# Cross-attention block and sign-constrained FFN with layernorms and residuals

A Trainium2 kernel in Tile, and a series of changes to it. Each change is traced through the code, then its result is given.

The kernel handles 16 batches in eight groups of two. TensorE does the projections (those of Q after group 0 and of the output by seven-product block schemes that accumulate in PSUM), the 32 attention heads and the FFN; VectorE does the statistics, softmax maxima and most of the projections' reads from PSUM, ScalarE the exponentials and copies, and the sync queue most of the loads. A Python object `Stream` decides the issue order under `tc.manual_schedule()`: generators in `queue` yield estimated microseconds, and events set with `stream.later` fire once `stream.now` reaches their time. Each group runs four attention windows, one per batch and half of the heads, and between their steps the stream issues the queued work of the previous and the next group. Tile adds the semaphores and gives each tag's tiles a fixed number of slots.

## The reference

~~~python
import numpy as np
import jax
import jax.numpy as jnp
def _softmax(x, axis=-1):
    return jax.nn.softmax(x, axis=axis)
def _gelu(x):
    return jax.nn.gelu(x, approximate=True)
def _silu(x):
    return jax.nn.silu(x)
def _sigmoid(x):
    return jax.nn.sigmoid(x)
def _layernorm(x, axis=-1, eps=1e-05):
    m = jnp.mean(x, axis=axis, keepdims=True)
    v = jnp.var(x, axis=axis, keepdims=True)
    return (x - m) / jnp.sqrt(v + eps)
def _scatter_add(tgt, idx, src, axis=0):
    return tgt.at[idx].add(src)
def _segment_sum(src, seg, n):
    return jax.ops.segment_sum(src, seg, n)
kernel_name = 'mk_xattn_ffn_d1_seqx_r4_00892d'
def setup_inputs(seed: int=0):
    np.random.seed(seed)
    _w = jnp.asarray
    def _rec_inputs():
        import jax
        import jax.numpy as jnp
        _rk = jax.random.key(seed)
        x = -0.0003929 + 0.9999 * jax.random.normal(jax.random.fold_in(_rk, 1), (16, 128, 1024), jnp.float32)
        _lenS = 128 - jax.random.randint(jax.random.fold_in(_rk, 7), (16,), 0, max(1, 128 // 4) + 1, jnp.int32)
        _lenS2 = 128 - jax.random.randint(jax.random.fold_in(_rk, 8), (16,), 0, max(1, 128 // 4) + 1, jnp.int32)
        _ctx_4096P = jax.random.normal(jax.random.fold_in(_rk, 11), (16, 16, 1024), jnp.float32)
        _ctx_4096c = jax.random.dirichlet(jax.random.fold_in(_rk, 511), 0.3 * jnp.ones((16,), jnp.float32), (16, 128))
        _ctx_4096t = jnp.einsum('bsk,bkd->bsd', _ctx_4096c, _ctx_4096P)
        _ctx_4096t = _ctx_4096t * jax.lax.rsqrt(jnp.mean(jnp.square(_ctx_4096t)) + 1e-12) * 0.953939
        ctx_4096 = 2.81802e-05 + 1.00001 * (_ctx_4096t + 0.3 * jax.random.normal(jax.random.fold_in(_rk, 611), (16, 128, 1024), jnp.float32))
        return (x, ctx_4096)
    x, ctx_4096 = _rec_inputs()
    def _L0_xattn_setup():
        import jax, jax.numpy as jnp
        import numpy as np
        EMBED = 1024
        NUM_Q = 32
        NUM_KV = 8
        GROUPS = NUM_Q // NUM_KV
        HEAD_DIM = EMBED // NUM_Q
        KV_DIM = HEAD_DIM * NUM_KV
        key = jax.random.key(seed)
        ks = jax.random.split(key, 12)
        B, S = (2, 512)
        s = 0.02
        return {'query': jax.random.normal(ks[0], (B, S, EMBED), jnp.float32), 'key': jax.random.normal(ks[1], (B, S, EMBED), jnp.float32), 'value': jax.random.normal(ks[2], (B, S, EMBED), jnp.float32), 'Wq': jax.random.normal(ks[3], (EMBED, EMBED), jnp.float32) * s, 'bq': jnp.zeros((EMBED,), jnp.float32), 'Wk': jax.random.normal(ks[4], (EMBED, KV_DIM), jnp.float32) * s, 'bk': jnp.zeros((KV_DIM,), jnp.float32), 'Wv': jax.random.normal(ks[5], (EMBED, KV_DIM), jnp.float32) * s, 'bv': jnp.zeros((KV_DIM,), jnp.float32), 'Wo': jax.random.normal(ks[6], (EMBED, EMBED), jnp.float32) * s, 'bo': jnp.zeros((EMBED,), jnp.float32)}
    _L0_xattn_all = _L0_xattn_setup()
    _L0_xattn_in = {k: v for k, v in _L0_xattn_all.items() if k in ('Wq', 'bq', 'Wk', 'bk', 'Wv', 'bv', 'Wo', 'bo')}
    del _L0_xattn_all
    def _L0_ffn_setup():
        import jax, jax.numpy as jnp
        import numpy as np
        import math
        P = 0.8
        key = jax.random.key(seed)
        k1, k2 = jax.random.split(key)
        B, S, IN_DIM, FEATURES = (4, 512, 1024, 1024)
        x = jax.random.normal(k1, (B, S, IN_DIM), dtype=jnp.float32)
        kernel = jax.random.bernoulli(k2, 0.1, (IN_DIM, FEATURES))
        scale = jnp.asarray(1.0 / math.sqrt(IN_DIM), dtype=jnp.float32)
        return {'x': x, 'kernel': kernel, 'scale': scale}
    _L0_ffn_all = _L0_ffn_setup()
    _L0_ffn_in = {k: v for k, v in _L0_ffn_all.items() if k in ('kernel', 'scale')}
    del _L0_ffn_all
    return {'x': x, 'ctx_4096': ctx_4096, 'L0_xattn_Wq': _L0_xattn_in['Wq'], 'L0_xattn_bq': _L0_xattn_in['bq'], 'L0_xattn_Wk': _L0_xattn_in['Wk'], 'L0_xattn_bk': _L0_xattn_in['bk'], 'L0_xattn_Wv': _L0_xattn_in['Wv'], 'L0_xattn_bv': _L0_xattn_in['bv'], 'L0_xattn_Wo': _L0_xattn_in['Wo'], 'L0_xattn_bo': _L0_xattn_in['bo'], 'L0_ffn_kernel': _L0_ffn_in['kernel'], 'L0_ffn_scale': _L0_ffn_in['scale']}
def reference(x, ctx_4096, L0_xattn_Wq, L0_xattn_bq, L0_xattn_Wk, L0_xattn_bk, L0_xattn_Wv, L0_xattn_bv, L0_xattn_Wo, L0_xattn_bo, L0_ffn_kernel, L0_ffn_scale):
    import jax
    import jax.numpy as jnp
    def _L0_xattn_ref(query, key, value, Wq, bq, Wk, bk, Wv, bv, Wo, bo):
        import jax, jax.numpy as jnp
        import numpy as np
        EMBED = 1024
        NUM_Q = 32
        NUM_KV = 8
        GROUPS = NUM_Q // NUM_KV
        HEAD_DIM = EMBED // NUM_Q
        KV_DIM = HEAD_DIM * NUM_KV
        B, S, _ = query.shape
        Q = query @ Wq + bq
        K = key @ Wk + bk
        V = value @ Wv + bv
        Q = Q.reshape(B, S, NUM_KV, GROUPS, HEAD_DIM).transpose(0, 2, 3, 1, 4)
        K = K.reshape(B, S, NUM_KV, HEAD_DIM).transpose(0, 2, 1, 3)
        V = V.reshape(B, S, NUM_KV, HEAD_DIM).transpose(0, 2, 1, 3)
        scale = 1.0 / jnp.sqrt(jnp.asarray(HEAD_DIM, query.dtype))
        scores = jnp.einsum('bhgqd,bhkd->bhgqk', Q, K) * scale
        w = jax.nn.softmax(scores, axis=-1)
        y = jnp.einsum('bhgqk,bhkd->bhgqd', w, V)
        y = y.transpose(0, 3, 1, 2, 4).reshape(B, S, EMBED)
        return y @ Wo + bo
    def _L0_ffn_ref(x, kernel, scale):
        import jax, jax.numpy as jnp
        import numpy as np
        import math
        P = 0.8
        in_dim = x.shape[-1]
        num_excitatory = round(in_dim * P)
        x_exc = x[..., :num_excitatory]
        x_inh = x[..., num_excitatory:]
        x_ei = jnp.concatenate([x_exc, -P / (1.0 - P) * x_inh], axis=-1)
        out = jnp.einsum('bsi,if->bsf', x_ei, kernel.astype(x_ei.dtype))
        return scale * out
    x = x + _L0_xattn_ref(_layernorm(x, axis=-1), ctx_4096, ctx_4096, L0_xattn_Wq, L0_xattn_bq, L0_xattn_Wk, L0_xattn_bk, L0_xattn_Wv, L0_xattn_bv, L0_xattn_Wo, L0_xattn_bo)
    x = x + _L0_ffn_ref(_layernorm(x, axis=-1), L0_ffn_kernel, L0_ffn_scale)
    return x
_drawn_inputs = setup_inputs
def setup_inputs(seed=0):
    import zlib
    import numpy as np
    out = dict(_drawn_inputs(seed))
    spreads = {'L0_xattn_bq': (0.0, 0.8),
     'L0_xattn_bk': (0.0, 0.8),
     'L0_xattn_bv': (0.0, 0.1),
     'L0_xattn_bo': (0.0, 0.1)}
    factors = {}
    for name, (base, spread) in spreads.items():
        noise = np.random.default_rng([zlib.crc32(name.encode()), seed]).standard_normal(out[name].shape)
        drawn = base * np.exp(spread * noise) if base else spread * noise
        out[name] = jnp.asarray(drawn.astype(out[name].dtype))
    for name, factor in factors.items():
        out[name] = (out[name] * factor).astype(out[name].dtype)
    return out
~~~

## The kernel

This version passes the check below.

~~~python
import math
from contextlib import ExitStack
import concourse.bass as bass
import concourse.tile as tile
from concourse import mybir
from concourse.masks import make_identity
from concourse._compat import with_exitstack
FP = mybir.dt.float32
FR = mybir.dt.float32r
U8 = mybir.dt.uint8
AF = mybir.ActivationFunctionType
ALU = mybir.AluOpType
AX = mybir.AxisListType
PSUM = bass.MemoryType.PSUM
P = 128
EPS = 1e-5
FRACTION_EXC = 0.8
class Stream:
    def __init__(self):
        self.queue, self.events, self.now, self.n = [], [], 0.0, 0
    def add(self, *gens):
        self.queue.extend(gens)
    def later(self, us, fn):
        self.n += 1
        self.events.append((self.now + us, self.n, fn))
    def fire(self):
        event = min(self.events)
        self.events.remove(event)
        self.now += event[2]() or 0.0
    def piece(self):
        while self.queue:
            try:
                self.now += next(self.queue[0])
                return True
            except StopIteration:
                self.queue.pop(0)
        return False
    def run(self, until, keep=lambda: False):
        while self.now < until or keep():
            while self.events and min(self.events)[0] <= self.now:
                self.fire()
            if not self.piece():
                if not self.events:
                    return
                self.fire()
    def drain(self):
        while self.queue or self.events:
            self.run(self.now + 1.0)
def mixed(dense, light, skip=0, every=1):
    for n, us in enumerate(dense):
        yield us
        if n >= skip and (n - skip) % every == 0:
            yield next(light, 0.0)
    yield from light
def once(fn, *args):
    fn(*args)
    yield 0.0
@with_exitstack
def kernel_body(
    ctx: ExitStack,
    tc: tile.TileContext,
    x: bass.AP,
    key_value: bass.AP,
    Wq: bass.AP,
    bq: bass.AP,
    Wk: bass.AP,
    bk: bass.AP,
    Wv: bass.AP,
    bv: bass.AP,
    Wo: bass.AP,
    bo: bass.AP,
    ffn_w: bass.AP,
    ffn_scale: bass.AP,
    out: bass.AP,
):
    nc = tc.nc
    B, S, D = x.shape
    KV = Wk.shape[1]
    F = ffn_w.shape[1]
    HD = 32
    NG = D // KV
    NI = P // HD
    NA = KV // P
    NC = D // P
    XB = 3
    GB = 2
    T = GB * S
    HALF = 512
    assert S == P and F == D and NG == NI and NC == NA * NG
    n_exc = round(D * FRACTION_EXC)
    w_inh = -FRACTION_EXC / (1.0 - FRACTION_EXC)
    scale = 1.0 / math.sqrt(HD)
    const = ctx.enter_context(tc.tile_pool(name="const", bufs=1))
    dram = ctx.enter_context(tc.tile_pool(name="dram", bufs=1, space=bass.MemoryType.DRAM))
    work = ctx.enter_context(tc.tile_pool(name="work", bufs=1))
    small = ctx.enter_context(tc.tile_pool(name="small", bufs=4))
    ps_mm = ctx.enter_context(tc.tile_pool(name="ps_mm", bufs=2, space=PSUM))
    ps_tp = ctx.enter_context(tc.tile_pool(name="ps_tp", bufs=2, space=PSUM))
    ps_sc = ctx.enter_context(tc.tile_pool(name="ps_sc", bufs=4, space=PSUM))
    ident = const.tile([P, P], FP, name="ident")
    make_identity(nc, ident)
    minus_half = const.tile([P, 1], FP, name="minus_half")
    nc.gpsimd.memset(minus_half, -0.5)
    wk_sb = const.tile([P, NC, KV], FP, name="wk_sb")
    wv_sb = const.tile([P, NC, KV], FP, name="wv_sb")
    wf_sb = const.tile([P, NC, F], FR, name="wf_sb")
    bqT = const.tile([P, NA, NG], FP, name="bqT")
    bkT = const.tile([P, NA], FP, name="bkT")
    bv_b = const.tile([P, KV], FP, name="bv_b")
    bo_b = const.tile([P, D], FP, name="bo_b")
    fscale = const.tile([P, 1], FP, name="fscale")
    xs, xns, cs = {}, {}, {}
    NB = P // 32
    def load_ctx(b):
        c_t = work.tile([P, NB, NC, 32], FP, tag="ctx", name=f"ctx{b}", bufs=2)
        src = key_value[b].rearrange("(t r) (k c f) -> k r t (c f)", r=32, k=NB, c=NC)
        for k in range(NB):
            dst = c_t[k * 32 : (k + 1) * 32].rearrange("r t c f -> r t (c f)")
            nc.sync.dma_start(out=dst, in_=src[k])
        cs[b] = c_t
    def load_by_quadrants(dst, w):
        src = w.rearrange("(k c f) n -> k f c n", k=NB, f=32)
        for k in range(NB):
            nc.sync.dma_start(out=dst[k * 32 : (k + 1) * 32], in_=src[k])
    def load_x(b):
        x_t = work.tile([P, D], FP, tag="xn", name=f"xn{b}", bufs=3)
        nc.sync.dma_start(out=x_t, in_=x[b])
        xns[b] = x_t
    def load_residual(b, us=4.0):
        x_t = work.tile([P, D], FP, tag="x", name=f"x{b}", bufs=XB)
        nc.sync.dma_start(out=x_t, in_=x[b])
        xs[b] = x_t
        for k in range(4):
            cut = slice(k * D // 4, (k + 1) * D // 4)
            stream.later(
                4.0 + us * k,
                lambda cut=cut: nc.gpsimd.tensor_add(x_t[:, cut], x_t[:, cut], bo_b[:, cut]) and None,
            )
    load_ctx(0)
    load_by_quadrants(wv_sb, Wv)
    load_ctx(1)
    load_by_quadrants(wk_sb, Wk)
    load_x(0)
    load_x(1)
    nc.gpsimd.dma_start(out=bkT, in_=bk)
    nc.gpsimd.dma_start(out=bv_b, in_=bv.partition_broadcast(P))
    nc.gpsimd.dma_start(out=bqT, in_=bq.rearrange("p (a g) -> p a g", a=NA))
    nc.gpsimd.dma_start(out=fscale, in_=ffn_scale.partition_broadcast(P))
    nc.sync.dma_start(out=bo_b, in_=bo.partition_broadcast(P))
    bqs = const.tile([P, NA, NG], FP, name="bqs")
    PIECE = 1024
    RING = 8
    feed, pieces = [], []
    def want(src):
        feed.append(src)
        return len(feed) - 1
    def fetch():
        n = len(pieces)
        if n < len(feed):
            t = work.tile([P, PIECE], FP, tag="piece", name=f"piece{n}", bufs=RING)
            src = feed[n]()
            nc.sync.dma_start(out=t.rearrange("p (c n) -> p c n", c=src.shape[1]), in_=src)
            pieces.append(t)
    def q_block(r, o, k):
        src = Wq.rearrange("(r c p) n -> r p c n", r=2, p=P)[r]
        at = o * HALF + k * HALF // 2
        return src[:, :, at : at + HALF // 2]
    def o_block(r, o, k):
        src = Wo.rearrange("(r k c p) n -> r k p c n", r=2, k=2, p=P)[r, k]
        return src[:, :, o * HALF : (o + 1) * HALF]
    sums = {
        (w, n, k): dram.tile([P, PIECE], FP, name=f"{w}_{n}_{k}")
        for w in "qo"
        for n in range(1, 5)
        for k in range(2)
    }
    def want_sum(w, n, k):
        c = 4 if w == "q" else 2
        return want(lambda: sums[w, n, k].rearrange("p (c n) -> p c n", c=c))
    raws = []
    def load_ffn():
        fw = ffn_w.rearrange("(c p) n -> p c n", p=P)
        for h in range(2):
            raw = work.tile([P, NC // 2, F], U8, tag="x", name=f"raw{h}", bufs=XB)
            nc.sync.dma_start(out=raw, in_=fw[:, h * NC // 2 : (h + 1) * NC // 2])
            raws.append(raw)
    def convert_ffn():
        row_w = const.tile([P, 1], FP, name="row_w")
        nc.gpsimd.memset(row_w, 1.0)
        nc.gpsimd.affine_select(
            out=row_w,
            in_=row_w,
            compare_op=ALU.is_ge,
            fill=w_inh,
            base=n_exc % P - 1,
            pattern=[[0, 1]],
            channel_multiplier=-1,
        )
        def chunk_(c):
            raw = raws[c // (NC // 2)][:, c % (NC // 2)]
            if (c + 1) * P <= n_exc:
                nc.scalar.copy(wf_sb[:, c], raw)
            else:
                w = w_inh if c * P >= n_exc else row_w
                nc.scalar.activation(wf_sb[:, c], raw, AF.Copy, scale=w)
        for c in range(NC):
            stream.later(2.0 * c, lambda c=c: chunk_(c))
    def half_stats(stats, src, k):
        nc.vector.bn_stats(stats[:, k], src[:, k * HALF : (k + 1) * HALF])
    def normalize(dst, src, stats, name):
        mv = small.tile([P, 2], FP, tag="mv", name=f"mv_{name}")
        nc.vector.bn_aggr(mv, stats)
        ve = small.tile([P, 1], FP, tag="ve", name=f"ve_{name}")
        nc.vector.tensor_scalar_add(ve, mv[:, 1:2], EPS)
        rstd = small.tile([P, 1], FP, tag="rstd", name=f"rs_{name}")
        nc.gpsimd.tensor_tensor(rstd, ve, minus_half, ALU.pow)
        nc.vector.tensor_scalar(dst, src, mv[:, 0:1], rstd, ALU.subtract, ALU.mult)
    def new_stats(name):
        return small.tile([P, D // HALF, 6], FP, tag="stats", name=f"st_{name}")
    def accumulate(mm, pairs):
        n = len(pairs)
        for k, (lhsT, rhs) in enumerate(pairs):
            nc.tensor.matmul(mm, lhsT=lhsT, rhs=rhs, start=k == 0, stop=k == n - 1)
            if k % 2 == 1 and k < n - 1:
                yield 2 * rhs.shape[-1] / 600
    cTs, xTs, kTs, vs, qTs = {}, {}, {}, {}, {}
    HC = NC // 2
    def turned(store, srcs, grp, h, name, batches=range(GB)):
        if (grp, h) not in store:
            store[grp, h] = work.tile([P, HC, T], FP, tag="tT", name=f"{name}T{grp}_{h}", bufs=3)
        for j in batches:
            b = grp * GB + j
            src = srcs.pop(b) if h == 1 else srcs[b]
            tp = ps_tp.tile([P, HC, P], FP, tag="tp", name=f"tp_{name}{b}_{h}")
            for c in range(HC):
                at = (h * HC + c) * P
                nc.tensor.transpose(tp[:, c], src[:, at : at + P], ident)
            nc.scalar.copy(store[grp, h][:, :, j * S : (j + 1) * S], tp)
            yield 0.45
    def turn_ctx(b, h):
        grp, j = b // GB, b % GB
        if (grp, h) not in cTs:
            cTs[grp, h] = work.tile([P, HC, T], FP, tag="tT", name=f"cT{grp}_{h}", bufs=3)
        src = cs.pop(b) if h == 1 else cs[b]
        nc.vector.transpose(
            cTs[grp, h][:, :, j * S : (j + 1) * S].rearrange("p c (t n) -> p t c n", t=NB),
            src[:, :, h * HC : (h + 1) * HC],
        )
    def prep_ctx(grp, *us):
        for n, at in enumerate(us):
            stream.later(at, lambda n=n: turn_ctx(grp * GB + n % GB, n // GB))
    def prep_x(grp, h):
        yield from turned(xTs, xns, grp, h, "x")
    def chunk(store, grp, c):
        return store[grp, c // HC][:, c % HC]
    def norm_x(b):
        stats = new_stats(f"a{b}")
        for k in range(D // HALF):
            half_stats(stats, xns[b], k)
        normalize(xns[b], xns[b], stats, f"a{b}")
    def prep_k(grp):
        kT = work.tile([P, NA, T], FP, tag="kT", name=f"kT{grp}", bufs=2)
        kTs[grp] = kT
        for a in range(NA):
            mm = ps_mm.tile([P, T], FP, tag="mm", name=f"k_{grp}_{a}")
            yield from accumulate(
                mm, [(wk_sb[:, c, a * P : (a + 1) * P], chunk(cTs, grp, c)) for c in range(NC)]
            )
            nc.scalar.activation(kT[:, a], mm, AF.Identity, bias=bkT[:, a : a + 1])
            yield 0.85
    def prep_v(grp, batches=range(GB)):
        for j in batches:
            b = grp * GB + j
            v = work.tile([P, KV], FP, tag="v", name=f"v{b}", bufs=4)
            mm = ps_mm.tile([P, KV], FP, tag="mm", name=f"v_{b}")
            yield from accumulate(
                mm, [(chunk(cTs, grp, c)[:, j * S : (j + 1) * S], wv_sb[:, c]) for c in range(NC)]
            )
            nc.vector.tensor_add(v, mm, bv_b)
            vs[b] = v
            yield 0.85
    S4 = [P, NG, S]
    ADD, SUB, MULT = ALU.add, ALU.subtract, ALU.mult
    def prep_q_plain(a, at):
        for j in range(GB):
            qTs[j, a] = work.tile(S4, FP, tag="qT", name=f"qT{j}_{a}", bufs=6)
        for g in range(NG):
            mm = ps_mm.tile([P, GB, S], FP, tag="mm", name=f"q_{a}_{g}")
            k, cols = g // 2, slice(g % 2 * P, (g % 2 + 1) * P)
            yield from accumulate(
                mm,
                [
                    (
                        pieces[at[c // HC, k]].rearrange("p (c n) -> p c n", c=HC)[:, c % HC, cols],
                        chunk(xTs, 0, c),
                    )
                    for c in range(NC)
                ],
            )
            nc.scalar.activation(
                qTs[0, a][:, g], mm[:, 0], AF.Identity, bias=bqs[:, a, g : g + 1], scale=scale
            )
            nc.vector.tensor_scalar(
                qTs[1, a][:, g], mm[:, 1], scale, bqs[:, a, g : g + 1], MULT, ADD
            )
            yield 0.85
    def product(mm, pairs, start):
        for n, (part, some) in enumerate(pairs):
            for k, (lhsT, rhs) in enumerate(some):
                nc.tensor.matmul(
                    mm if part is None else mm[:, part],
                    lhsT=lhsT,
                    rhs=rhs,
                    start=start and n == k == 0,
                    stop=k == len(some) - 1,
                    skip_group_check=True,
                )
                if k % 2 == 1:
                    yield 2 * rhs.shape[-1] / 600
    def seven(name, product_of, read):
        u = ps_mm.tile([P, HALF], FP, tag="mm", name=f"{name}_u")
        yield from product_of("a11 b11", u, True)
        read(u, "c11")
        mm = ps_mm.tile([P, HALF], FP, tag="mm", name=f"{name}_c")
        yield from product_of("a12 b21", mm, True)
        read(mm, "c11")
        yield from product_of("s2 t2", u, False)
        read(u, "c12")
        mm = ps_mm.tile([P, HALF], FP, tag="mm", name=f"{name}_v")
        yield from product_of("s1 t1", mm, True)
        read(mm, "c22")
        yield from product_of("s3 t3", u, False)
        read(u, "c22")
        yield from product_of("s4 b22", mm, False)
        read(mm, "c12")
        yield from product_of("a22 t4", u, False)
        read(u, "c21")
    PRODUCTS = ["a11 b11", "a12 b21", "s2 t2", "s1 t1", "s3 t3", "s4 b22", "a22 t4"]
    def prep_q(grp):
        blocks = {"a11": (0, 0), "a12": (1, 0), "a22": (1, 1)}
        ids = {}
        for prod in PRODUCTS:
            left = prod.split()[0]
            for k in range(2):
                if left in blocks:
                    r, o = blocks[left]
                    ids[prod, k] = want(lambda r=r, o=o, k=k: q_block(r, o, k))
                else:
                    ids[prod, k] = want_sum("q", int(left[1]), k)
        def run():
            half = {}
            for h in range(2):
                for j in range(GB):
                    half[f"b{h + 1}{j + 1}"] = xTs[grp, h][:, :, j * S : (j + 1) * S]
            t = {n: work.tile(S4, FP, tag="comb", name=f"t{n}_{grp}", bufs=4) for n in range(1, 5)}
            def sum_(n, left, right):
                right = t[right] if right in t else half[right]
                nc.vector.tensor_tensor(t[n], half[left], right, SUB)
                half[f"t{n}"] = t[n]
            for us, *args in (
                (1.0, 1, "b12", "b11"),
                (2.5, 2, "b22", 1),
                (7.0, 3, "b22", "b12"),
                (9.5, 4, "b21", 2),
            ):
                stream.later(us, lambda args=args: sum_(*args))
            b0 = grp * GB
            out = {
                f"c{o + 1}{j + 1}": work.tile(S4, FP, tag="qT", name=f"qT{b0 + j}_{o}", bufs=6)
                for o in range(NA)
                for j in range(GB)
            }
            for o in range(NA):
                for j in range(GB):
                    qTs[b0 + j, o] = out[f"c{o + 1}{j + 1}"]
            written = set()
            def product_of(prod, mm, start):
                rhs = half[prod.split()[1]]
                mm = mm.rearrange("p (g n) -> p g n", g=NG)
                for k in range(2):
                    w = pieces[ids[prod, k]].rearrange("p (c n) -> p c n", c=HC)
                    yield from product(
                        mm,
                        [
                            (
                                2 * k + g,
                                [(w[:, c, g * P : (g + 1) * P], rhs[:, c]) for c in range(HC)],
                            )
                            for g in range(2)
                        ],
                        start and k == 0,
                    )
                    fetch()
            def read(mm, c):
                mm = mm.rearrange("p (g n) -> p g n", g=NG)
                if c in written:
                    other = out[c]
                else:
                    other = bqs[:, int(c[1]) - 1].unsqueeze(2).to_broadcast(S4)
                written.add(c)
                nc.vector.scalar_tensor_tensor(out[c], mm, scale, other, MULT, ADD)
            yield from seven(f"q{grp}", product_of, read)
        return run()
    yTs = {}
    def scores(b, a):
        grp, cols = b // GB, slice(b % GB * S, (b % GB + 1) * S)
        qT, kT = qTs[b, a], kTs[grp]
        tiles = [ps_sc.tile([P, NG, S], FP, tag="sc", name=f"sc_{b}_{a}_{i}") for i in range(NI)]
        for g in range(NG):
            for i in range(NI):
                rows = slice(i * HD, (i + 1) * HD)
                nc.tensor.matmul(
                    tiles[i][:, g],
                    lhsT=qT[rows, g],
                    rhs=kT[rows, a, cols],
                    start=True,
                    stop=True,
                )
        return tiles
    def exponentials(b, a, i, tile_):
        n = f"{b}_{a}_{i}"
        negm = small.tile([P, NG], FP, tag="negm", name=f"negm_{n}")
        nc.vector.tensor_reduce(negm, tile_, AX.X, ALU.max, negate=True)
        p = work.tile([P, NG, S], FP, tag="p", name=f"p_{n}", bufs=4)
        total = small.tile([P, NG], FP, tag="total", name=f"total_{n}")
        for g in range(NG):
            nc.scalar.activation(
                p[:, g],
                tile_[:, g],
                AF.Exp,
                bias=negm[:, g : g + 1],
                accum_out=total[:, g : g + 1],
            )
        return p, total
    def divide(b, a, i, p, total):
        inv = small.tile([P, NG], FP, tag="inv", name=f"inv_{b}_{a}_{i}")
        nc.vector.reciprocal(inv, total)
        nc.vector.tensor_mul(p, p, inv.unsqueeze(2).to_broadcast([P, NG, S]))
    def turn(b, a, i, p):
        tp = ps_tp.tile([P, NG, S], FP, tag="tp", name=f"tpp_{b}_{a}_{i}")
        for g in range(NG):
            nc.tensor.transpose(tp[:, g], p[:, g], ident)
        pt = work.tile([P, NG, S], FP, tag="pt", name=f"pt_{b}_{a}_{i}", bufs=4)
        nc.scalar.copy(pt, tp)
        return pt
    def weighted(b, a, pts):
        mm = ps_tp.tile([P, NG, S], FP, tag="tp", name=f"av_{b}_{a}")
        for i in range(NI):
            h = a * NI + i
            nc.tensor.matmul(
                mm[i * HD : (i + 1) * HD],
                lhsT=vs[b][:, h * HD : (h + 1) * HD],
                rhs=pts[i],
                start=True,
                stop=True,
            )
        yTs[b, a] = work.tile(S4, FP, tag="yT", name=f"yT{b}_{a}", bufs=7)
        nc.scalar.copy(yTs[b, a], mm)
    x2Ts, x2ns, x2stats = {}, {}, {}
    def out_proj(grp):
        blocks = {"b11": (0, 0), "b21": (1, 0), "b22": (1, 1)}
        ids = {}
        for prod in PRODUCTS:
            right = prod.split()[1]
            for k in range(2):
                if right in blocks:
                    r, o = blocks[right]
                    ids[prod, k] = want(lambda r=r, o=o, k=k: o_block(r, o, k))
                else:
                    ids[prod, k] = want_sum("o", int(right[1]), k)
        def run():
            b0 = grp * GB
            half = {f"a{j + 1}{a + 1}": yTs.pop((b0 + j, a)) for j in range(GB) for a in range(NA)}
            s = {n: work.tile(S4, FP, tag="comb", name=f"s{n}_{grp}", bufs=4) for n in range(1, 5)}
            def sum_(n, left, right, op):
                left = s[left] if left in s else half[left]
                right = s[right] if right in s else half[right]
                nc.vector.tensor_tensor(s[n], left, right, op)
                half[f"s{n}"] = s[n]
            for us, *args in (
                (1.0, 1, "a22", "a21", ADD),
                (2.5, 2, 1, "a11", SUB),
                (7.0, 3, "a11", "a21", SUB),
                (9.5, 4, "a12", 2, SUB),
            ):
                stream.later(us, lambda args=args: sum_(*args))
            stats = [new_stats(f"f{b0 + j}") for j in range(GB)]
            reads = dict.fromkeys(["c11", "c12", "c21", "c22"], 0)
            def product_of(prod, mm, start):
                lhsT = half[prod.split()[0]]
                for k in range(2):
                    w = pieces[ids[prod, k]].rearrange("p (c n) -> p c n", c=2)
                    for c in range(2):
                        nc.tensor.matmul(
                            mm,
                            lhsT=lhsT[:, 2 * k + c],
                            rhs=w[:, c],
                            start=start and k == c == 0,
                            stop=k == c == 1,
                            skip_group_check=True,
                        )
                    fetch()
                    yield 2 * HALF / 600
            def read(mm, c):
                j, h = int(c[1]) - 1, int(c[2]) - 1
                x_t, cols = xs[b0 + j], slice(h * HALF, (h + 1) * HALF)
                nc.vector.tensor_add(x_t[:, cols], mm, x_t[:, cols])
                reads[c] += 1
                if reads[c] < (1 if c == "c21" else 2):
                    return
                stream.later(1.0, lambda: half_stats(stats[j], x_t, h) and None)
                if c in ("c12", "c21"):
                    x2n = work.tile([P, D], FP, tag="xn", name=f"x2n{b0 + j}", bufs=3)
                    x2ns[b0 + j] = x2n
                    us = 3.0 if c == "c12" else 4.5
                    stream.later(us, lambda: normalize(x2n, x_t, stats[j], f"f{b0 + j}"))
            yield from seven(f"o{grp}", product_of, read)
        return run()
    def ffn_transpose(b):
        hi = work.tile([P, NC, S], FR, tag="x2h", name=f"x2h{b}", bufs=2)
        lo = work.tile([P, NC, S], FR, tag="x2l", name=f"x2l{b}", bufs=2)
        src = x2ns.pop(b)
        x2Ts[b] = (lo, hi)
        for h in range(NC // 4):
            tp = ps_tp.tile([P, 4, P], FP, tag="tp", name=f"tp_f{b}_{h}")
            for j in range(4):
                c = 4 * h + j
                nc.tensor.transpose(tp[:, j], src[:, c * P : (c + 1) * P], ident)
            cut = slice(4 * h, 4 * h + 4)
            nc.scalar.copy(hi[:, cut], tp)
            nc.vector.tensor_tensor(lo[:, cut], tp, hi[:, cut], ALU.subtract)
            yield 0.45
    def ffn(b):
        parts, x_t = x2Ts.pop(b), xs.pop(b)
        for h in range(F // HALF):
            cut = slice(h * HALF, (h + 1) * HALF)
            mm = ps_mm.tile([P, HALF], FP, tag="mm", name=f"f_{b}_{h}")
            pairs = [(part[:, c], wf_sb[:, c, cut]) for c in range(NC) for part in parts]
            for us in accumulate(mm, pairs):
                yield us / 4
            nc.vector.scalar_tensor_tensor(
                x_t[:, cut], mm, fscale, x_t[:, cut], ALU.mult, ALU.add
            )
            if b == B - 1:
                nc.sync.dma_start(out=out[b][:, cut], in_=x_t[:, cut])
            yield 0.43
        if b < B - 1:
            nc.sync.dma_start(out=out[b], in_=x_t)
    def attend(b, a, length):
        tiles = scores(b, a)
        stream.now += 1.2
        pts = [None] * NI
        for i in range(NI):
            def first(i=i):
                p, total = exponentials(b, a, i, tiles[i])
                stream.later(2.3, lambda: divide(b, a, i, p, total))
                def third():
                    pts[i] = turn(b, a, i, p)
                    return 0.45
                stream.later(length / 2 - 3.0, third)
            stream.later(0.7 + 2.4 * i, first)
        return pts
    def combine(w, k, part):
        if w == "q":
            a11, a12, a21, a22 = [part[r, o] for o in range(2) for r in range(2)]
            ops = [(a22, a21, a22, ADD), (a21, a11, a21, SUB), (a11, a22, a11, SUB), (a12, a12, a11, SUB)]
            order = (a22, a11, a21, a12)
        else:
            b11, b12, b21, b22 = [part[r, o] for r in range(2) for o in range(2)]
            ops = [(b11, b12, b11, SUB), (b12, b22, b12, SUB), (b22, b22, b11, SUB), (b21, b21, b22, SUB)]
            order = (b11, b22, b12, b21)
        for dst, left, right, op in ops:
            for h in range(2):
                cols = slice(h * HALF, (h + 1) * HALF)
                nc.vector.tensor_tensor(dst[:, cols], left[:, cols], right[:, cols], op)
            yield
        for n, t in enumerate(order):
            nc.sync.dma_start(out=sums[w, n + 1, k], in_=t)
    def chain(*gens):
        for gen in gens:
            yield from gen
    def spread(gen, us, then=lambda: None):
        def step():
            if next(gen, "end") != "end":
                stream.later(us, step)
            else:
                then()
        stream.later(us, step)
    def load_o_part(k):
        part = {}
        for r in range(2):
            for o in range(2):
                tag = ("x2h", "x2l")[o]
                t = work.tile([P, PIECE], FP, tag=tag, name=f"wo{k}_{r}_{o}", bufs=2)
                nc.sync.dma_start(out=t.rearrange("p (c n) -> p c n", c=2), in_=o_block(r, o, k))
                part[r, o] = t
        return part
    BLOCKS = [(r, o) for r in range(2) for o in range(2)]
    NGRP = B // GB
    with tc.manual_schedule():
        stream = Stream()
        at_q = {}
        for k in range(2):
            for o in range(2):
                for r in range(2):
                    at_q[r, o, k] = want(lambda r=r, o=o, k=k: q_block(r, o, k))
        qs, os = {1: prep_q(1)}, {}
        for grp in range(NGRP):
            os[grp] = out_proj(grp)
            if grp + 2 < NGRP:
                qs[grp + 2] = prep_q(grp + 2)
        for _ in range(RING):
            fetch()
        o_parts = [load_o_part(0)]
        def plain(a):
            return prep_q_plain(a, {(r, k): at_q[r, a, k] for r in range(2) for k in range(2)})
        for j in range(GB):
            for h in range(2):
                turn_ctx(j, h)
            stream.add(prep_v(0, [j]))
        stream.add(prep_k(0))
        stream.run(0.0, lambda: len(stream.queue) > 1)
        nc.vector.tensor_scalar_mul(bqs, bqT, scale)
        for j in range(GB):
            norm_x(j)
        def sums_of_wo():
            def then():
                o_parts.append(load_o_part(1))
                for j in range(GB):
                    load_ctx(GB + j)
                for j in range(GB):
                    load_x(GB + j)
                load_ffn()
            stream.later(4.0, lambda: spread(combine("o", 0, o_parts[0]), 1.5, then))
        stream.add(prep_x(0, 0), prep_x(0, 1), once(sums_of_wo), plain(0))
        stream.run(0.0, lambda: stream.queue)
        def get_x(b, us):
            load_x(b)
            stream.later(us, lambda: norm_x(b))
        def get_ctx(grp):
            if grp < NGRP:
                for j in range(GB):
                    load_ctx(grp * GB + j)
        def residuals(grp):
            for j in range(GB):
                load_residual(grp * GB + j, 1.0 if grp == 0 else 4.0)
        def sums_of_wq(k):
            def then():
                for _ in range(4):
                    fetch()
                if k == 1:
                    spread(combine("o", 1, o_parts[1]), 2.5)
            spread(combine("q", k, {(r, o): pieces[at_q[r, o, k]] for r, o in BLOCKS}), 1.5, then)
        def between(gen, n, fn, *args):
            for i, us in enumerate(gen):
                yield us
                if i + 1 == n:
                    fn(*args)
        for grp in range(NGRP):
            b0, b1, nxt = grp * GB, grp * GB + 1, grp + 1
            p0, p1 = b0 - 2, b0 - 1
            first, more = grp == 0, nxt < NGRP
            last = grp == NGRP - 1
            length = 17.4 if first else 24.0 if grp < NGRP - 2 else 22.0
            if first:
                stream.add(
                    once(prep_ctx, nxt, 2.0, 5.0),
                    between(plain(1), 9, sums_of_wq, 0),
                    once(sums_of_wq, 1),
                    once(turn_ctx, nxt * GB, 1),
                    once(turn_ctx, nxt * GB + 1, 1),
                    once(norm_x, nxt * GB),
                    prep_k(nxt),
                    once(get_ctx, nxt + 1),
                    once(norm_x, nxt * GB + 1),
                    prep_v(nxt),
                    prep_x(nxt, 0),
                    prep_x(nxt, 1),
                    once(convert_ffn),
                    between(qs[nxt], 40, residuals, grp),
                )
            elif more:
                stream.add(
                    once(get_x, nxt * GB, 14.0),
                    once(prep_ctx, nxt, 3.7, 8.0, 13.0, 18.0),
                    os[grp - 1],
                    once(get_ctx, nxt + 1),
                    prep_k(nxt),
                    mixed(prep_v(nxt), chain(ffn_transpose(p0), ffn_transpose(p1)), 1, 2),
                    once(get_x, nxt * GB + 1, 5.0),
                )
                if nxt < NGRP - 1:
                    stream.add(ffn(p0), mixed(ffn(p1), prep_x(nxt, 0), 12))
                else:
                    stream.add(mixed(ffn(p0), prep_x(nxt, 0), 14))
                stream.add(once(residuals, grp), prep_x(nxt, 1), qs[nxt])
            else:
                stream.add(
                    os[grp - 1],
                    mixed(ffn(p1 - 2), ffn_transpose(p0), 10, 2),
                    once(load_residual, b0, 2.0),
                    mixed(ffn(p0), ffn_transpose(p1), 8, 2),
                    once(load_residual, b1, 2.0),
                )
            if not more:
                for q in range(2 * NA):
                    b, a = grp * GB + q % GB, q // GB
                    start = stream.now
                    pts = attend(b, a, 15.0)
                    stream.later(15.0, lambda b=b, a=a, pts=pts: weighted(b, a, pts) or 1.0)
                    stream.run(start + 12.0)
                stream.drain()
                break
            for q in range(2 * NA):
                b, a = grp * GB + q % GB, q // GB
                start = stream.now
                pts = attend(b, a, length)
                if q == 2 * NA - 1:
                    stream.run(start + length - 2.0, lambda: stream.queue)
                else:
                    stream.run(start + length - 2.0)
                stream.run(stream.now, lambda: None in pts)
                weighted(b, a, pts)
                stream.now += 1.0
        stream.add(
            os[NGRP - 1],
            mixed(ffn(B - 3), ffn_transpose(B - 2), 10, 2),
            mixed(ffn(B - 2), ffn_transpose(B - 1), 8, 2),
            ffn(B - 1),
        )
        stream.drain()
_INS = [
    "x",
    "ctx_4096",
    "L0_xattn_Wq",
    "L0_xattn_bq",
    "L0_xattn_Wk",
    "L0_xattn_bk",
    "L0_xattn_Wv",
    "L0_xattn_bv",
    "L0_xattn_Wo",
    "L0_xattn_bo",
    "L0_ffn_kernel",
    "L0_ffn_scale",
]
_OUTS = [((16, 128, 1024), "float32")]
def kernel(**inputs):
    import numpy as _np
    import concourse.bacc as _bacc
    import concourse.tile as _tile
    from concourse import mybir as _mybir
    from concourse.bass_utils import run_bass_kernel_spmd as _run
    nc = _bacc.Bacc("TRN2", target_bir_lowering=False, num_devices=1)
    arrays, args = {}, []
    for name in _INS:
        a = _np.ascontiguousarray(inputs[name])
        if name == "L0_xattn_Wq":
            a = _np.ascontiguousarray(a.reshape(1024, 2, 4, 4, 32).transpose(0, 1, 3, 2, 4)).reshape(1024, 1024)
        elif name == "L0_xattn_bq":
            a = _np.ascontiguousarray(a.reshape(2, 4, 4, 32).transpose(1, 3, 0, 2)).reshape(128, 8)
        elif name == "L0_xattn_bk":
            a = _np.ascontiguousarray(a.reshape(2, 128).transpose(1, 0))
        elif name == "L0_xattn_Wo":
            a = _np.ascontiguousarray(a.reshape(2, 4, 4, 32, 1024).transpose(0, 2, 1, 3, 4)).reshape(1024, 1024)
        arrays[f"in_{name}_dram"] = a
        args.append(nc.dram_tensor(f"in_{name}_dram", a.shape, _mybir.dt.from_np(a.dtype), kind="ExternalInput").ap())
    for i, (shape, dtype) in enumerate(_OUTS):
        dt = _mybir.dt.from_np(_np.dtype(dtype))
        args.append(nc.dram_tensor(f"out_{i}_dram", shape, dt, kind="ExternalOutput").ap())
    with _tile.TileContext(nc) as tc:
        kernel_body(tc, *args)
    r = _run(nc, [arrays], core_ids=[0])
    got = tuple(r.results[0][f"out_{i}_dram"] for i in range(len(_OUTS)))
    return got[0]
~~~

## The check

Each version is built for the chip and then run in the instruction-level simulator with its race detector on. The run must end, and the outputs must be finite and agree with the reference within bounds. A version can fail by a data race (a PSUM bank conflict among them), a semaphore race, a deadlock, NaN or inf, wrong values, a read of memory that it has not written, or a refusal by the build. The simulator fills memory that was never written with NaN and refuses most reads of bytes that still belong to an earlier tile. Tile gives a tile its slot at its first write; tiles of one tag take their slots in the order in which the code first writes them, while other ready work may be reordered; a deadlock over slots is found when the kernel is built.

## Change 1, to the kernel above

~~~diff
--- before.py
+++ after.py
@@ -205,6 +205,26 @@
                 nc.scalar.activation(wf_sb[:, c], raw, AF.Copy, scale=w)
         for c in range(NC):
             stream.later(2.0 * c, lambda c=c: chunk_(c))
+    def through_dram(row, name, then):
+        there = dram.tile([P, NB, D // NB], FP, name=f"dram_{name}")
+        nc.sync.dma_start(out=there.rearrange("p k n -> p (k n)"), in_=row)
+        def back():
+            c_t = work.tile([P, NB, NC, 32], FP, tag="xn", name=f"turn_{name}", bufs=4)
+            src = there.rearrange("(t r) k n -> k r t n", r=32)
+            for k in range(NB):
+                dst = c_t[k * 32 : (k + 1) * 32].rearrange("r t c f -> r t (c f)")
+                nc.sync.dma_start(out=dst, in_=src[k])
+            stream.later(5.0, lambda: then(c_t))
+        stream.later(3.5, back)
+    def normalize_to_dram(src, stats, name, then):
+        row = work.tile([P, D], FP, tag="xn", name=f"row_{name}", bufs=4)
+        normalize(
+            row.rearrange("p (k c f) -> p c k f", k=NB, c=NC),
+            src.rearrange("p (c k f) -> p c k f", k=NB, c=NC),
+            stats,
+            name,
+        )
+        through_dram(row, name, then)
     def half_stats(stats, src, k):
         nc.vector.bn_stats(stats[:, k], src[:, k * HALF : (k + 1) * HALF])
     def normalize(dst, src, stats, name):
@@ -454,7 +474,7 @@
                 start=True,
                 stop=True,
             )
-        yTs[b, a] = work.tile(S4, FP, tag="yT", name=f"yT{b}_{a}", bufs=7)
+        yTs[b, a] = work.tile(S4, FP, tag="yT", name=f"yT{b}_{a}", bufs=6)
         nc.scalar.copy(yTs[b, a], mm)
     x2Ts, x2ns, x2stats = {}, {}, {}
     def out_proj(grp):
@@ -509,27 +529,50 @@
                 if reads[c] < (1 if c == "c21" else 2):
                     return
                 stream.later(1.0, lambda: half_stats(stats[j], x_t, h) and None)
-                if c in ("c12", "c21"):
-                    x2n = work.tile([P, D], FP, tag="xn", name=f"x2n{b0 + j}", bufs=3)
+                if c in ("c12", "c21") and b0 + j < B - 2 * GB:
+                    us = 3.0 if c == "c12" else 4.5
+                    b = b0 + j
+                    stream.later(
+                        us,
+                        lambda: normalize_to_dram(
+                            x_t, stats[j], f"f{b}", lambda c_t: ffn_split(b, c_t)
+                        ),
+                    )
+                elif c in ("c12", "c21"):
+                    x2n = work.tile([P, D], FP, tag="xn", name=f"x2n{b0 + j}", bufs=4)
                     x2ns[b0 + j] = x2n
                     us = 3.0 if c == "c12" else 4.5
                     stream.later(us, lambda: normalize(x2n, x_t, stats[j], f"f{b0 + j}"))
             yield from seven(f"o{grp}", product_of, read)
         return run()
-    def ffn_transpose(b):
+    def new_parts(b):
         hi = work.tile([P, NC, S], FR, tag="x2h", name=f"x2h{b}", bufs=2)
         lo = work.tile([P, NC, S], FR, tag="x2l", name=f"x2l{b}", bufs=2)
+        x2Ts[b] = (lo, hi)
+    def split(b, h, tp):
+        lo, hi = (part[:, 4 * h : 4 * h + 4] for part in x2Ts[b])
+        nc.scalar.copy(hi, tp)
+        nc.vector.tensor_tensor(lo, tp, hi, ALU.subtract)
+    def ffn_transpose(b):
+        new_parts(b)
         src = x2ns.pop(b)
-        x2Ts[b] = (lo, hi)
         for h in range(NC // 4):
             tp = ps_tp.tile([P, 4, P], FP, tag="tp", name=f"tp_f{b}_{h}")
             for j in range(4):
                 c = 4 * h + j
                 nc.tensor.transpose(tp[:, j], src[:, c * P : (c + 1) * P], ident)
-            cut = slice(4 * h, 4 * h + 4)
-            nc.scalar.copy(hi[:, cut], tp)
-            nc.vector.tensor_tensor(lo[:, cut], tp, hi[:, cut], ALU.subtract)
+            split(b, h, tp)
             yield 0.45
+    def ffn_split(b, c_t, h=0):
+        if h == 0:
+            new_parts(b)
+        tp = ps_tp.tile([P, 4, P], FP, tag="tp", name=f"tp_f{b}_{h}")
+        nc.vector.transpose(
+            tp.rearrange("p c (t n) -> p t c n", t=NB), c_t[:, :, 4 * h : 4 * h + 4]
+        )
+        split(b, h, tp)
+        if h == 0:
+            stream.later(1.7, lambda: ffn_split(b, c_t, 1))
     def ffn(b):
         parts, x_t = x2Ts.pop(b), xs.pop(b)
         for h in range(F // HALF):
@@ -661,7 +704,7 @@
             p0, p1 = b0 - 2, b0 - 1
             first, more = grp == 0, nxt < NGRP
             last = grp == NGRP - 1
-            length = 17.4 if first else 24.0 if grp < NGRP - 2 else 22.0
+            length = 17.4 if first else 23.0 if grp < NGRP - 2 else 21.6
             if first:
                 stream.add(
                     once(prep_ctx, nxt, 2.0, 5.0),
~~~

The change sends the normalized FFN input of batches below `B - 2 * GB` through DRAM and `ffn_split`, gives the new `xn` tiles four slots, cuts `yT` to six and shortens the attention windows. Two things are to be checked: whether every batch that reaches `ffn_transpose` has its entry in `x2ns`, and whether the `xn` and `yT` slots fit in SBUF beside the other pools.

In `read` of `out_proj`, batches 0 to 11 (`b0 + j < B - 2 * GB`) go to `normalize_to_dram`; only 12 to 15 are stored in `x2ns`. Group 1 still queues `chain(ffn_transpose(p0), ffn_transpose(p1))` with `p0` = 0, and `ffn_transpose` executes `src = x2ns.pop(b)`. Batch 0 has no entry, so that call would raise a KeyError. It stands behind `os[0]` and the 6.8 us of `prep_k(nxt)`.

Per partition an `xn` slot takes 4,096 bytes and a `yT` slot 2,048. The kernel's tiles sum to 209,600 bytes; one more `xn` and one fewer `yT` give 211,648. The Trainium skill's page "SBUF — State Buffer" leaves about 208 KiB, so there is room.

The slot counts themselves clash. `load_x(0)` allocates tag `xn` with `bufs=3`, and `row` asks for `bufs=4`, while tiles of one tag share one set of slots. The request is due 3.0 us after the last `c12` read of `os[0]`; the product `a22 t4` then takes 3.41 us, so it fires before `prep_k` starts. It is met ahead of `ffn_transpose(0)`, and the build refuses `row`.

Verdict: the build refuses it.

Result: the version was refused by the build.

~~~text
AssertionError: In a pool, same tags must have the same bufs, align_bytes and offset, but bufs 4 != 3 or align_bytes 32 != 32 or offset None != None for xn
  line 41, in run: self.fire()
  line 29, in fire: self.now += event[2]() or 0.0
  line 537, in <lambda>: lambda: normalize_to_dram(
  line 220, in normalize_to_dram: row = work.tile([P, D], FP, tag="xn", name=f"row_{name}", bufs=4)
~~~

## Change 2, to the kernel above

~~~diff
--- before.py
+++ after.py
@@ -661,7 +661,7 @@
             p0, p1 = b0 - 2, b0 - 1
             first, more = grp == 0, nxt < NGRP
             last = grp == NGRP - 1
-            length = 17.4 if first else 24.0 if grp < NGRP - 2 else 22.0
+            length = 17.4 if first else 23.0 if grp < NGRP - 2 else 21.6
             if first:
                 stream.add(
                     once(prep_ctx, nxt, 2.0, 5.0),
~~~

The change shortens `length`, the stream time given to each attention step, from 24.0 to 23.0 in the middle groups and from 22.0 to 21.6 in the later ones. Two things are to be checked: whether `divide` is still issued before `turn` reads the same `p` tile, and whether `scores` releases `qT` slots before the reads in `prep_q` need them.

`first` issues `exponentials` and, from the same `now`, sets `divide` 2.3 us ahead and `third` `length / 2 - 3.0` us ahead. That is 8.5 for groups 1 to 5 and 7.8 for group 6; group 0 keeps 5.7, and group 7 calls `attend(b, a, 15.0)`, which gives 4.5. `fire` takes `min(self.events)`, so the `tensor_mul` on `p` is always issued before the transposes in `turn`, and Tile makes those wait for its write.

Tag `qT` has six slots, four of them held by the current group when it starts (groups 1 to 6; group 0 keeps its length). `prep_q` first writes `c11`, `c12`, `c22` and `c21`, in that order. Two take the free slots. `c22` needs the slot that `scores(b0, 0)` releases, issued before any queued piece; `c21` needs that of `scores(b1, 0)`, issued at `q` = 1. Before `c21` come `os[grp - 1]`, 14 pieces of 1.71 us, and the seven products of `qs[nxt]`, 3.41 us each: 47.8 us. The first window ends little more than 21.0 or 19.6 us after its start. Both releasing `scores` calls are therefore issued before the writes that need them.

Verdict: it passes the check.

Result: the version passed the check.

## Change 3, on top of change 2

~~~diff
--- before.py
+++ after.py
@@ -205,6 +205,26 @@
                 nc.scalar.activation(wf_sb[:, c], raw, AF.Copy, scale=w)
         for c in range(NC):
             stream.later(2.0 * c, lambda c=c: chunk_(c))
+    def through_dram(row, name, then):
+        there = dram.tile([P, NB, D // NB], FP, name=f"dram_{name}")
+        nc.sync.dma_start(out=there.rearrange("p k n -> p (k n)"), in_=row)
+        def back():
+            c_t = work.tile([P, NB, NC, 32], FP, tag="xn", name=f"turn_{name}", bufs=3)
+            src = there.rearrange("(t r) k n -> k r t n", r=32)
+            for k in range(NB):
+                dst = c_t[k * 32 : (k + 1) * 32].rearrange("r t c f -> r t (c f)")
+                nc.sync.dma_start(out=dst, in_=src[k])
+            stream.later(5.0, lambda: then(c_t))
+        stream.later(3.5, back)
+    def normalize_to_dram(src, stats, name, then):
+        row = work.tile([P, D], FP, tag="xn", name=f"row_{name}", bufs=3)
+        normalize(
+            row.rearrange("p (k c f) -> p c k f", k=NB, c=NC),
+            src.rearrange("p (c k f) -> p c k f", k=NB, c=NC),
+            stats,
+            name,
+        )
+        through_dram(row, name, then)
     def half_stats(stats, src, k):
         nc.vector.bn_stats(stats[:, k], src[:, k * HALF : (k + 1) * HALF])
     def normalize(dst, src, stats, name):
@@ -253,6 +273,21 @@
         yield from turned(xTs, xns, grp, h, "x")
     def chunk(store, grp, c):
         return store[grp, c // HC][:, c % HC]
+    def turn_x(b):
+        grp, j = b // GB, b % GB
+        x_t, stats = xns.pop(b), new_stats(f"a{b}")
+        for k in range(D // HALF):
+            half_stats(stats, x_t, k)
+        def turn(c_t, h=0):
+            if (grp, h) not in xTs:
+                xTs[grp, h] = work.tile([P, HC, T], FP, tag="tT", name=f"xT{grp}_{h}", bufs=3)
+            nc.vector.transpose(
+                xTs[grp, h][:, :, j * S : (j + 1) * S].rearrange("p c (t n) -> p t c n", t=NB),
+                c_t[:, :, h * HC : (h + 1) * HC],
+            )
+            if h == 0:
+                stream.later(1.5, lambda: turn(c_t, 1))
+        normalize_to_dram(x_t, stats, f"x{b}", turn)
     def norm_x(b):
         stats = new_stats(f"a{b}")
         for k in range(D // HALF):
@@ -509,27 +544,50 @@
                 if reads[c] < (1 if c == "c21" else 2):
                     return
                 stream.later(1.0, lambda: half_stats(stats[j], x_t, h) and None)
-                if c in ("c12", "c21"):
+                if c in ("c12", "c21") and b0 + j < B - 2 * GB:
+                    us = 3.0 if c == "c12" else 4.5
+                    b = b0 + j
+                    stream.later(
+                        us,
+                        lambda: normalize_to_dram(
+                            x_t, stats[j], f"f{b}", lambda c_t: ffn_split(b, c_t)
+                        ),
+                    )
+                elif c in ("c12", "c21"):
                     x2n = work.tile([P, D], FP, tag="xn", name=f"x2n{b0 + j}", bufs=3)
                     x2ns[b0 + j] = x2n
                     us = 3.0 if c == "c12" else 4.5
                     stream.later(us, lambda: normalize(x2n, x_t, stats[j], f"f{b0 + j}"))
             yield from seven(f"o{grp}", product_of, read)
         return run()
-    def ffn_transpose(b):
+    def new_parts(b):
         hi = work.tile([P, NC, S], FR, tag="x2h", name=f"x2h{b}", bufs=2)
         lo = work.tile([P, NC, S], FR, tag="x2l", name=f"x2l{b}", bufs=2)
+        x2Ts[b] = (lo, hi)
+    def split(b, h, tp):
+        lo, hi = (part[:, 4 * h : 4 * h + 4] for part in x2Ts[b])
+        nc.scalar.copy(hi, tp)
+        nc.vector.tensor_tensor(lo, tp, hi, ALU.subtract)
+    def ffn_transpose(b):
+        new_parts(b)
         src = x2ns.pop(b)
-        x2Ts[b] = (lo, hi)
         for h in range(NC // 4):
             tp = ps_tp.tile([P, 4, P], FP, tag="tp", name=f"tp_f{b}_{h}")
             for j in range(4):
                 c = 4 * h + j
                 nc.tensor.transpose(tp[:, j], src[:, c * P : (c + 1) * P], ident)
-            cut = slice(4 * h, 4 * h + 4)
-            nc.scalar.copy(hi[:, cut], tp)
-            nc.vector.tensor_tensor(lo[:, cut], tp, hi[:, cut], ALU.subtract)
+            split(b, h, tp)
             yield 0.45
+    def ffn_split(b, c_t, h=0):
+        if h == 0:
+            new_parts(b)
+        tp = ps_tp.tile([P, 4, P], FP, tag="tp", name=f"tp_f{b}_{h}")
+        nc.vector.transpose(
+            tp.rearrange("p c (t n) -> p t c n", t=NB), c_t[:, :, 4 * h : 4 * h + 4]
+        )
+        split(b, h, tp)
+        if h == 0:
+            stream.later(1.7, lambda: ffn_split(b, c_t, 1))
     def ffn(b):
         parts, x_t = x2Ts.pop(b), xs.pop(b)
         for h in range(F // HALF):
@@ -634,9 +692,9 @@
             stream.later(4.0, lambda: spread(combine("o", 0, o_parts[0]), 1.5, then))
         stream.add(prep_x(0, 0), prep_x(0, 1), once(sums_of_wo), plain(0))
         stream.run(0.0, lambda: stream.queue)
-        def get_x(b, us):
+        def get_x(b, us, then=norm_x):
             load_x(b)
-            stream.later(us, lambda: norm_x(b))
+            stream.later(us, lambda: then(b))
         def get_ctx(grp):
             if grp < NGRP:
                 for j in range(GB):
@@ -679,21 +737,33 @@
                     once(convert_ffn),
                     between(qs[nxt], 40, residuals, grp),
                 )
+            elif nxt < NGRP - 1:
+                stream.add(
+                    once(prep_ctx, nxt, 3.7, 8.0, 13.0, 18.0),
+                    os[grp - 1],
+                    once(get_ctx, nxt + 1),
+                    once(get_x, nxt * GB, 6.0, turn_x),
+                    prep_k(nxt),
+                    once(get_x, nxt * GB + 1, 6.0, turn_x),
+                    prep_v(nxt),
+                    ffn(p0),
+                    ffn(p1),
+                    once(residuals, grp),
+                    qs[nxt],
+                )
             elif more:
                 stream.add(
                     once(get_x, nxt * GB, 14.0),
                     once(prep_ctx, nxt, 3.7, 8.0, 13.0, 18.0),
                     os[grp - 1],
-                    once(get_ctx, nxt + 1),
                     prep_k(nxt),
-                    mixed(prep_v(nxt), chain(ffn_transpose(p0), ffn_transpose(p1)), 1, 2),
+                    prep_v(nxt),
                     once(get_x, nxt * GB + 1, 5.0),
+                    mixed(ffn(p0), prep_x(nxt, 0), 14),
+                    once(residuals, grp),
+                    prep_x(nxt, 1),
+                    qs[nxt],
                 )
-                if nxt < NGRP - 1:
-                    stream.add(ffn(p0), mixed(ffn(p1), prep_x(nxt, 0), 12))
-                else:
-                    stream.add(mixed(ffn(p0), prep_x(nxt, 0), 14))
-                stream.add(once(residuals, grp), prep_x(nxt, 1), qs[nxt])
             else:
                 stream.add(
                     os[grp - 1],
~~~

The change replaces most TensorE transposes of the normalized attention and FFN inputs with a DRAM round trip and VectorE transposes, and reorders the middle groups' work. Two things are to be checked: whether each of the three `xn` slots is released without waiting on an instruction queued behind the one needing it, and whether `xTs` and `x2Ts` are filled before `qs[nxt]` and `ffn` read them.

In group 1, at `q` = 1, take stream times from the window's start, each event firing at the end of the running piece. `load_x(5)` writes `xn5` at 14.0. `back` writes `turn_f1` at 15.7 and sets `ffn_split` for 20.7. `back` writes `turn_x4` at 17.05 and sets `turn` for 22.05. `turn_x(5)`, due 6.0 after its load, fires at 20.06, and the `tensor_scalar` in `normalize` makes the first write of `row_x5`, a fourth tile on three `xn` slots.

None is free. `xn5` is released only by that same `tensor_scalar`, its last reader. `turn_f1` waits for two `nc.vector.transpose` in `ffn_split`, `turn_x4` for two in `turn`. All four are issued later to VectorE, whose queue is strict FIFO by the Trainium skill's page "PSUM — Partial Sum Buffer". The write waits for instructions behind itself: deadlock.

The other place holds in issue order. `x2Ts[0]` is filled at 15.7 and 17.9, and `ffn(p0)` starts after 21.7; batch 5's transposes are issued near 30, before `qs[nxt]`, which follows 13.7 us of `ffn`.

Verdict: it deadlocks.

Result: the version deadlocked.

~~~text
DeadlockException: Deadlock detected!
Tile row_x5_1516 (needed by I-1523, InstTensorScalarPtr from kernel.py::237) is waiting for a slot of tag 'xn' of pool 'work' (bufs=3); all of that tag's slots are held by turn_f1_1468, turn_x4_1488, xn5_1460.
If the tiles on a line above must be live at the same time, raise bufs= for their tag or give some of them another tag.
  line 840, in kernel: with _tile.TileContext(nc) as tc:
~~~
